# A change to a kernel

A Trainium2 kernel in Tile. Each change is traced through the code before it is run; then its result is given, and at the end why.

## The inputs

From the reference program:

~~~python
kernel_name = 'mk_seq_preln_d1_jaxref_r4_b75da5'
~~~

The reference program's inputs, by name, type and shape:

~~~text
L0_attn_x: float32 [4, 2048, 256]
L0_attn_Wq: float32 [256, 256]
L0_attn_bq: float32 [256]
L0_attn_Wk: float32 [256, 256]
L0_attn_bk: float32 [256]
L0_attn_Wv: float32 [256, 256]
L0_attn_bv: float32 [256]
L0_attn_Wo: float32 [256, 256]
L0_attn_bo: float32 [256]
L0_attn_prior_lambda: float32 []
L0_ffn_wqkv: float32 [2, 256, 1536]
L0_ffn_q_scale: float32 [2, 64]
L0_ffn_k_scale: float32 [2, 64]
L0_ffn_wo: float32 [2, 512, 256]
L0_ffn_ln_g: float32 [2, 256]
L0_ffn_ln_b: float32 [2, 256]
L0_ffn_w1: float32 [2, 256, 1364]
L0_ffn_b1: float32 [2, 1364]
L0_ffn_w2: float32 [2, 682, 256]
L0_ffn_b2: float32 [2, 256]
~~~

## The kernel

This version passes the check below. Parts that the changes do not touch are left out, as marked.

~~~python
from contextlib import ExitStack
from functools import partial
import numpy as np
import concourse.bass as bass
import concourse.tile as tile
from concourse import mybir
from concourse._compat import with_exitstack
F32 = mybir.dt.float32
F32R = mybir.dt.float32r
BF16 = mybir.dt.bfloat16
AF = mybir.ActivationFunctionType
ALU = mybir.AluOpType
AX = mybir.AxisListType
PSUM = bass.MemoryType.PSUM
DRAM = bass.MemoryType.DRAM
P = 128
D = 256
B, N = 4, 2048
NC = N // P
QT = 512
NQT = N // QT
NH, HD = 16, 16
VS = HD + 1
VW = NH * VS + 16
KS, KM = 6 * HD, 6 * HD + 3
LEAD = 21
PLACE_AT = 1
PROJECT_AT, STRIDE, XT_BUFS = 60, 3, 4
REACH = 60
BAND = P + 2 * (REACH - 1)
WIDE = QT
SECOND, TURN = 21, 9
PART, MORE, P1 = 2, 1, 3
ORDER = "s0 s3 d0 d1 x3 s1 x0 e1 e0 w f x1 s2 x2".split()
LOWEST = -3.0e38
DEPTH, LH, LD = 2, 8, 64
INNER = LH * LD
HID = 682
FULL = HID // P
TAIL = HID - FULL * P
TB = 64
NB = 2 * FULL + 1
EPS = 1e-5
SLOTS, FETCH_AT = 32, -70
AT = {
    "spread": (-20, -11, -8),
    "product": (-1, 5, 22),
    "scale": (0, 13),
    "square_sum": (10, 15),
    "rotate": (17, 34),
    "unit": (22, 15, 41),
    "turn": (36, 41),
    "parts": (51, 52, 44, 44),
    "sim": (54, 59, 62, 59),
    "masked": (59, 59, 63, 63),
    "weights": (59, 61, 69, 70),
    "normalize": (73, 77, 75, 77),
    "turn_p": (81, 81, 82, 84),
    "copied": (88, 90, 88, 93),
    "weigh": (93, 99),
    "out": (100, 104, 109, 110),
    "stats": (211, 219),
    "normed": (227, 235, 236, 231),
    "turn_n": (239, 244),
    "high_n": (243, 248),
    "low_n": (257, 254),
    "expand": (257, 259, 261, 262, 269, 272, 273, 285, 295, 299, 305),
    "gate": (269, 270, 273, 279, 282, 282),
    "gelu": (284,),
    "middle": (296, 286, 297, 302, 320, 314),
    "high_m": (297, 306, 308, 309, 320, 329),
    "low_m": (301, 308, 310, 314, 320, 338),
    "contract": (306, 314, 318, 328, 335, 338),
    "before": (332, 324),
    "after": (352, 359),
}
MASKED = -1e30
C_MASK, C_ID = 0, 3 * P
C_BAND = 4 * P
C_ALL = C_BAND + BAND
def host_constants():
    i = np.arange(P)
    out = np.zeros((P, C_ALL), np.float32)
    for at in (0, 2 * P):
        out[:, C_MASK + at : C_MASK + at + P] = np.where(i[None, :] < i[:, None], MASKED, 0.0)
    out[:, C_MASK + P : C_MASK + 2 * P] = np.where(i[None, :] > i[:, None], MASKED, 0.0)
    out[:, C_ID : C_ID + P] = np.eye(P)
    d = np.abs(i[:, None] + (REACH - 1) - np.arange(BAND)[None, :]).astype(np.float32)
    prior = np.zeros_like(d)
    for period, weight, sigma in ((1.0, 0.8, 0.5), (30.0, 0.4, 2.0)):
        prior = prior + np.float32(weight) * np.exp(
            -((d - np.float32(period)) ** 2) / np.float32(2.0 * sigma**2)
        )
    out[:, C_BAND:] = prior
    return out
def rotary_tables():
    half = np.arange(0, LD, 2, dtype=np.float32)
    inv_freq = np.float32(1.0) / np.float32(10000.0) ** (half / np.float32(LD))
    t = np.arange(N, dtype=np.float32)
    freqs = t[:, None] * inv_freq[None, :]
    base = (half + np.float32(0.4 * LD)) / np.float32(1.4 * LD)
    power = (t - np.float32(N // 2)) / np.float32(P // 2)
    scale = base[None, :] ** power[:, None]
    cos, sin = np.cos(freqs), np.sin(freqs)
    out = np.stack([cos * scale, sin * scale, cos / scale, sin / scale], 1).astype(np.float32)
    return np.ascontiguousarray(out.reshape(NC, P, 4, LD // 2).transpose(1, 0, 2, 3))
class Timetable:
    def __init__(self):
        self.runs = {}
        self.slot = 0
    def put(self, slot, piece):
        self.runs.setdefault(slot, []).append(piece)
    def add(self, gen, start, stride=1):
        def piece():
            if next(gen, self) is not self:
                self.put(self.slot + stride, piece)
        self.put(start, piece)
    def run(self, until=None):
        while self.runs and (until is None or self.slot < until):
            for piece in self.runs.pop(self.slot, []):
                piece()
            self.slot += 1
# ... lines 123 to 145 left out
):
    nc = tc.nc
    batches = x.shape[0]
    cp = ctx.enter_context(tc.tile_pool(name="const", bufs=1))
    small = ctx.enter_context(tc.tile_pool(name="small", bufs=4))
    dp = ctx.enter_context(tc.tile_pool(name="dram", bufs=1, space=DRAM))
    cst = cp.tile([P, C_BAND], F32, tag="cst", name="cst")
# ... lines 153 to 155 left out
    nhalf = cp.tile([P, 16], F32, tag="nhalf", name="nhalf")
    nc.gpsimd.memset(nhalf, -0.5)
    def bf16_parts(eng, dst, src, rest):
        eng.tensor_copy(dst[0], src)
        eng.tensor_tensor(rest, src, dst[0], ALU.subtract)
        eng.tensor_copy(dst[1], rest)
        eng.tensor_tensor(dst[2], rest, dst[1], ALU.subtract)
    lw, b1s, b2s, tables = [], [], [], []
    for l in range(DEPTH):
# ... lines 165 to 168 left out
        lw.append({key: dp.tile(v, F32, tag=f"{key}{l}", name=f"{key}{l}") for key, v in w.items()})
        b1s.append(cp.tile([P, NB], F32, tag=f"b1{l}", name=f"b1{l}"))
        b2s.append(cp.tile([P, D], F32, tag=f"b2{l}", name=f"b2{l}"))
        tables.append(dp.tile([P, NC, 4, LD], F32, tag=f"td{l}", name=f"td{l}"))
    def prepare_layers(wp, psum):
        def load(dst, src):
            tc.keep_in_program_order(nc.sync.dma_start(dst, src))
        def staged(width, name):
            return wp.tile([P, width], F32, tag="s", name=f"s_{name}")
        def store(s, dst, at, name):
            width = s.shape[1]
            h = wp.tile([P, width], F32R, tag="h", name=f"h_{name}")
            low = wp.tile([P, width], F32R, tag="l", name=f"l_{name}")
            tc.keep_in_program_order(nc.scalar.copy(h, s))
            tc.keep_in_program_order(
                nc.gpsimd.tensor_tensor(low, s, h.bitcast(F32), ALU.subtract)
            )
            yield
            load(dst[:, 0, at : at + width], h.bitcast(F32))
            load(dst[:, 1, at : at + width], low.bitcast(F32))
        for l in range(DEPTH):
# ... lines 190 to 193 left out
            lb = wp.tile([P, 2, 2], F32, tag="lb", name=f"lb{l}")
            sc = wp.tile([P, 2, LD], F32, tag="sc", name=f"sc{l}")
# ... lines 196 to 292 left out
    def inverse_root(dst, var, least, op):
        nc.vector.tensor_scalar(var, var, least, None, op)
        nc.gpsimd.tensor_tensor(dst, var, nhalf[:, : var.shape[1]], ALU.pow)
    def norm_stats(parts, name, pinned=False):
        n = len(parts)
        mv = small.tile([P, n, 2], F32, tag=f"mv{n}", name=f"mv_{name}")
        for i, pieces in enumerate(parts):
            st = small.tile([P, len(pieces), 6], F32, tag=f"st{len(pieces)}", name=f"st_{name}_{i}")
            for j, piece in enumerate(pieces):
                stats = nc.vector.bn_stats(st[:, j, :], piece)
                if pinned:
                    tc.keep_in_program_order(stats)
            nc.vector.bn_aggr(mv[:, i, :], st)
        var = small.tile([P, n], F32, tag=f"var{n}", name=f"var_{name}")
        nc.vector.tensor_copy(var, mv[:, :, 1])
        rstd = small.tile([P, n], F32, tag=f"rstd{n}", name=f"rstd_{name}")
        inverse_root(rstd, var, EPS, ALU.add)
        return mv, rstd
    def evacuate(h, l, ps):
        nc.scalar.copy(h, ps)
        nc.vector.tensor_tensor(l, ps, h.bitcast(F32), ALU.subtract)
    def dense(ps, lefts, rights, last=True, first=True):
        n = len(lefts)
        for k in range(n):
            (lh, ll), (rh, rl) = lefts[k], rights[k]
            for i, (a, c) in enumerate(((lh, rh), (lh, rl), (ll, rh))):
                nc.tensor.matmul(
                    ps, a, c, start=first and k == 0 and i == 0,
                    stop=last and k == n - 1 and i == 2,
                )
    def rows(t):
        return t.rearrange("c p d -> (c p) d")
    def group(t, g):
        return rows(t)[4 * g * P : (4 * g + 4) * P, :].rearrange("(c p) d -> p c d", p=P)
    def kept(key):
        return [
            dp.tile([NC, P, D], F32, tag=f"{key}{b}", name=f"{key}{b}") for b in range(batches)
        ]
    x1s, fs = kept("x1"), [kept(f"f{l}") for l in range(DEPTH)]
    def attention():
        with ExitStack() as es:
            lp = es.enter_context(tc.tile_pool(name="lw", bufs=2))
            qp = es.enter_context(tc.tile_pool(name="ap", bufs=2))
            vp = es.enter_context(tc.tile_pool(name="av", bufs=1))
            ep = es.enter_context(tc.tile_pool(name="ae", bufs=10))
            sp = es.enter_context(tc.tile_pool(name="as", bufs=3))
            kp = es.enter_context(tc.tile_pool(name="ak", bufs=1))
            op = es.enter_context(tc.tile_pool(name="ao", bufs=2))
            hp = es.enter_context(tc.tile_pool(name="ah", bufs=1))
            xp = es.enter_context(tc.tile_pool(name="ax", bufs=2))
            p1 = es.enter_context(tc.tile_pool(name="p1", bufs=P1, space=PSUM))
            p2 = es.enter_context(tc.tile_pool(name="p2", bufs=7 - P1, space=PSUM))
            pacc = es.enter_context(tc.tile_pool(name="pa", bufs=1, space=PSUM))
            def psum(name):
                return p2.tile([P, 512], F32, tag="ps", name=name)
            def load_x(b, g, queue=nc.gpsimd):
                t = xp.tile([P, 4, D], F32, tag="x", name=f"x{b}_{g}")
                queue.dma_start(t, group(x[b].rearrange("(c p) d -> c p d", p=P), g))
                return t
            x_first = hp.tile([P, NC, D], F32, tag="oall", name="x_first")
            def load_first(g):
                nc.sync.dma_start(
                    x_first[:, 4 * g : 4 * g + 4], group(x[0].rearrange("(c p) d -> c p d", p=P), g)
                )
            load_first(0)
            bqk_sb = hp.tile([P, 2, 2], F32, tag="bqk", name="bqk_sb")
            nc.sync.dma_start(bqk_sb, bqk)
            load_first(1)
            w = hp.tile([P, 2, 4, 2, D], F32R, tag="w", name="aw")
            def load_w(i):
                s = op.tile([P, 2, D], F32, tag="o", name=f"ws{i}")
                nc.sync.dma_start(s, wqkvo[i].rearrange("(k p) f -> p k f", p=P))
                scale = 1.0 if i else 0.25
                nc.scalar.activation(w[:, 0, i], s, AF.Copy, scale=scale)
                nc.vector.scalar_tensor_tensor(
                    w[:, 1, i], s, scale, w[:, 0, i].bitcast(F32), ALU.mult, ALU.subtract
                )
# ... lines 370 to 373 left out
            ident_b = hp.tile([P, P], BF16, tag="idb", name="ident_b")
            nc.vector.tensor_copy(ident_b, ident)
            lam_sb = hp.tile([P, 1], F32, tag="lam", name="lam_sb")
# ... lines 377 to 379 left out
            for i in range(2):
                v = vp.tile([P, NC, VW], F32, tag=f"v{i}", name=f"v{i}")
                vs.append((v, v[:, :, : NH * VS].rearrange("p c (h d) -> p c h d", d=VS)))
            kds = [
                kp.tile([P, N // 2], BF16, tag=f"kd{i}", name=f"kd{i}") for i in range(2)
            ]
            for i in range(3):
                t = kp.tile([P, N], BF16, tag=f"ks{i}", name=f"ks{i}")
                kst.append(t)
            scratch = [
                [
                    [dp.tile([3, P, N], BF16, tag=f"sc{i}{m}{b}", name=f"sc{i}{m}_{b}") for m in range(2)]
# ... lines 392 to 395 left out
            scratch_d = [
                [dp.tile([3, P, N // 2], BF16, tag=f"sd{m}{b}", name=f"sd{m}_{b}") for m in range(2)]
                for b in range(batches)
            ]
            scratch_k = [
                [dp.tile([P, QT], F32, tag=f"sk{m}{g}", name=f"sk{m}{g}") for g in range(NQT)]
# ... lines 402 to 404 left out
            def normed(b, g):
# ... lines 406 to 410 left out
                neg = small.tile([P, 4], F32, tag="nmean", name=f"nmean_{b}_{g}")
# ... lines 412 to 420 left out
                t = xts[b, g] = [
                    xp.tile([P, 2, QT], F32R, tag=f"xT{i}", name=f"xT{i}_{b}_{g}", bufs=XT_BUFS)
# ... lines 423 to 432 left out
            def project_qk(b, i, m, g):
# ... lines 434 to 443 left out
                if b or m:
                    part = qp.tile([P, 3, QT], BF16, tag="part", name=f"part_{name}", bufs=PART)
                    rest = qp.tile([P, QT], F32, tag="rest", name=f"rest_{name}")
                    stored = [(slice(0, 3), part)]
                    part = [part[:, a] for a in range(3)]
                else:
                    stored = [
                        (at, ep.tile([P, 2, QT], BF16, tag="e", name=f"part{n}_{name}")[:, : at.stop - at.start])
# ... lines 452 to 454 left out
                    rest = ep.tile([P, QT], F32, tag="e", name=f"rest_{name}")
                    if i:
                        keys[g] = op.tile([P, QT], F32, tag="o", name=f"keys{g}")
# ... lines 458 to 473 left out
            def differences(b, m, i):
                name = f"{b}_{m}_{i}"
                dst = scratch_d[b][m][:, :, i * QT : (i + 1) * QT].rearrange("a p t -> p a t")
                if b or m:
                    left = qp.tile([P, QT], F32, tag="kb", name=f"kl_{name}", bufs=1)
                    right = qp.tile([P, QT], F32, tag="rest", name=f"kr_{name}")
# ... lines 480 to 482 left out
                    part = qp.tile([P, 3, QT], BF16, tag="part", name=f"partd_{name}", bufs=PART)
# ... lines 484 to 487 left out
                else:
                    left, right = keys.pop(2 * i), keys.pop(2 * i + 1)
                    parts = [
                        ep.tile([P, 2, QT], BF16, tag="e", name=f"partd{n}_{name}") for n in range(2)
# ... lines 492 to 535 left out
            def load_head(h):
                b, own = divmod(h, NH)
                m, r = own // 8, slice((own % 8) * HD, (own % 8 + 1) * HD)
                q = qst[h] = sp.tile([P, N], BF16, tag="qs", name=f"qs_{h}")
# ... lines 540 to 551 left out
            def load_differences(h, cols):
                b, own = divmod(h, NH)
                m, r = own // 8, slice((own % 8) * HD, (own % 8 + 1) * HD)
                at = 0
                for n in (3, 2, 1):
                    nc.sync.dma_start(
                        kds[h % 2][at : at + n * HD, cols], scratch_d[b][m][:n, r, cols]
                    )
                    at += n * HD
            def in_band(first, at):
                off = at * P - (REACH - 1)
                lo, hi = max(first, off), min(first + QT, off + BAND)
                return lo - first, hi - first, lo - off, hi - off
            tops, negs = {}, {}
            def by_band(qc, kt):
                at = WIDE + kt * QT - qc * P
                first = WIDE - (REACH - 1)
                return wide[:, at : at + QT] if first - QT < at < first + BAND else None
            mores = {}
            def chunk(u):
                return (u + TURN) % NC
            def apart(u, half):
                return any(by_band(chunk(u), 2 * half + i) is not None for i in range(2))
            def products(u, kt, keys):
                h, qc = u // NC, chunk(u)
                if h not in tops:
                    tops[h] = small.tile([P, NC, 4], F32, tag="tops", name=f"tops_{h}")
                    nc.gpsimd.memset(tops[h], LOWEST)
                ps = p1.tile([P, QT], F32, tag="s1", name=f"s1_{u}_{kt}")
                nc.tensor.matmul(
                    ps, qst[h][:KS, qc * P : (qc + 1) * P], keys, start=True, stop=True
                )
                return ps
            def tile_max(u, kt):
                h, qc = u // NC, chunk(u)
                ps = products(u, kt, kst[h % 3][:KS, kt * QT : (kt + 1) * QT])
                top = tops[h][:, qc, kt : kt + 1]
                prior = by_band(qc, kt)
                if prior is None:
                    nc.vector.tensor_reduce(top, ps, AX.X, ALU.max)
                else:
                    nc.vector.tensor_tensor_reduce(
                        ps, ps, prior, 1.0, LOWEST, ALU.add, ALU.max, top
                    )
            def right_max(u, half):
                if apart(u, half):
                    return tile_max(u, 2 * half + 1)
                ps = products(u, 2 * half + 1, kds[u // NC % 2][:KS, half * QT : (half + 1) * QT])
                more = mores[u, half] = ep.tile([P, QT], F32, tag="more", name=f"more_{u}", bufs=MORE)
                nc.scalar.activation(more, ps, AF.Relu)
            def left_max(u, half):
                if apart(u, half):
                    return tile_max(u, 2 * half)
                h, qc = u // NC, chunk(u)
                kt = 2 * half
                ps = products(u, kt, kst[h % 3][:KS, kt * QT : (kt + 1) * QT])
                more = mores.pop((u, half))
                nc.vector.tensor_tensor_reduce(
                    more, ps, more, 1.0, LOWEST, ALU.add, ALU.max, tops[h][:, qc, kt : kt + 1]
                )
            def negate(h):
                neg = small.tile([P, NC], F32, tag="neg", name=f"neg_{h}")
                nc.vector.tensor_reduce(neg, tops.pop(h), AX.X, ALU.max, negate=True)
                part = negs[h] = small.tile([P, 3, NC], BF16, tag="negp", name=f"negp_{h}")
                rest = small.tile([P, NC], F32, tag="negr", name=f"negr_{h}")
                bf16_parts(nc.vector, [part[:, i] for i in range(3)], neg, rest)
            def place_max(h):
                part = negs.pop(h)
                pt = p2.tile([P, 2 * QT], BF16, tag="ps", name=f"mt_{h}")
                nc.tensor.transpose(pt[: 3 * NC, :P], part.rearrange("p a c -> p (a c)"), ident_b)
                row = small.tile([3 * NC, P], BF16, tag="row", name=f"row_{h}")
                nc.scalar.copy(row, pt[: 3 * NC, :P])
                nc.sync.dma_start(
                    qst[h][KS:KM, :], row
                )
            es_, sums, accs, outs = {}, {}, {}, {}
            def by_dve(s, j):
                lo, hi = in_band(j * QT, s % NC)[:2]
                return lo < hi
            def score(s, j):
                h, kc = divmod(s, NC)
                q, k = qst[h], kst[h % 3]
                ps = sums[s, j] = psum(f"s2_{s}_{j}")
                lo, hi, blo, bhi = in_band(j * QT, kc)
                nc.tensor.matmul(
                    ps, k[:KM, kc * P : (kc + 1) * P], q[:KM, j * QT : (j + 1) * QT],
                    start=True, stop=True,
                )
                if by_dve(s, j):
                    nc.vector.tensor_tensor(ps[:, lo:hi], ps[:, lo:hi], band[:, blo:bhi], ALU.add)
            def weights(s, j):
                e = es_[s, j] = ep.tile([P, QT], F32, tag="e", name=f"e_{s}_{j}")
                nc.scalar.activation(e, sums.pop((s, j)), AF.Exp)
            def weigh(s):
                h, kc = divmod(s, NC)
                b, own = divmod(h, NH)
                if kc == 0:
                    accs[h] = pacc.tile([P, QT], F32, tag="acc", name=f"acc_{h}")
# ... lines 650 to 655 left out
                if kc == NC - 1:
                    del qst[h]
                    o = outs[h] = op.tile([P, QT], F32, tag="o", name=f"o_{h}")
                    nc.scalar.copy(o, accs.pop(h))
            o_all = {}
            def normalize(h):
                b, own = divmod(h, NH)
                if own == 0:
                    o_all[b] = hp.tile([P, NC, D], F32, tag="oall", name=f"oall{b}")
# ... lines 665 to 671 left out
                inv = small.tile([P, NC, 1], F32, tag="inv", name=f"inv_{h}")
# ... lines 673 to 680 left out
            def residual(b):
# ... lines 682 to 684 left out
                def fetch(g):
                    t = x1s_[g] = load_x(b, g, queue)
                    tc.keep_in_program_order(
                        nc.gpsimd.tensor_tensor(
                            t, t, bo_sb.unsqueeze(1).to_broadcast([P, 4, D]), ALU.add
                        )
                    )
                fetch(0)
                for g in range(4):
# ... lines 694 to 698 left out
                    oT = [
                        xp.tile([P, 2, QT], F32R, tag=f"xT{i}", name=f"oT{i}_{b}_{g}", bufs=XT_BUFS)
# ... lines 701 to 728 left out
                    neg = small.tile([P, 4], F32, tag="nmean", name=f"nmeanf_{b}_{g}")
                    nc.vector.tensor_scalar(neg, mv[:, :, 0], -1.0, None, ALU.mult)
                    f = xp.tile([P, 4, D], F32, tag="f", name=f"f_{b}_{g}", bufs=1)
# ... lines 732 to 743 left out
            def later(instruction):
                tc.keep_in_program_order(instruction)
# ... lines 746 to 764 left out
            bv_sb = hp.tile([P, D], F32, tag="bv", name="bv_sb")
            nc.sync.dma_start(bv_sb, bv.partition_broadcast(P))
            bo_sb = hp.tile([P, D], F32, tag="bo", name="bo_sb")
            nc.sync.dma_start(bo_sb, bo.partition_broadcast(P))
            band = hp.tile([P, BAND], F32, tag="band", name="band")
            nc.sync.dma_start(band, consts[:, C_BAND:])
            nc.vector.tensor_scalar(band, band, lam_sb, None, ALU.mult)
            wide = hp.tile([P, 2 * QT + P], BF16, tag="wide", name="wide")
            first = WIDE - (REACH - 1)
            later(nc.gpsimd.memset(wide[:, :first], 0.0))
            later(nc.gpsimd.memset(wide[:, first + BAND :], 0.0))
            nc.vector.tensor_copy(wide[:, first : first + BAND], band)
            for t in kst:
                later(nc.gpsimd.memset(t[KS:KM, :], 1.0))
            units = NH * NC
            total = batches * units
            fillers = Timetable()
            fillers.add(projections(0, ("v",)), 0)
            fillers.add(projections(0, ("second",)), SECOND, 2)
            fillers.add(prepare_layers(lp, psum), 24)
            for b in range(batches):
                if b:
                    fillers.add(projections(b, ("first", "second", "v")), (b - 1) * units + PROJECT_AT, STRIDE)
                fillers.add(residual(b), (b + 1) * units + LEAD + 3)
            es.enter_context(tc.manual_schedule(engines={mybir.EngineType.PE, mybir.EngineType.Activation, mybir.EngineType.DVE}))
            for t in range(total + LEAD + 3):
                s = t - LEAD
                if t < total and t % NC == 11 and t // NC + 1 < batches * NH:
                    load_head(t // NC + 1)
                    load_differences(t // NC + 1, slice(0, N // 2))
                tiles = range(NQT) if 0 <= s < total else ()
                early = [j for j in tiles if by_dve(s, j)]
                order = early + [j for j in tiles if j not in early]
                for step in ORDER:
                    what, i = step[0], int(step[1:] or 0)
                    if what in "de" and t < total:
                        half = int(apart(t, 0)) ^ i
                        if what == "d":
                            right_max(t, half)
                        else:
                            left_max(t, half)
                    elif what == "s" and tiles: score(s, order[i])
                    elif what == "x" and tiles: weights(s, order[i])
                    elif what == "f": fillers.run(t + 1)
                    elif what == "w" and 0 <= s - 1 < total: weigh(s - 1)
                h, at = divmod(t - NC, NC)
                if 0 <= h < batches * NH and at == 0:
                    negate(h)
                if 0 <= h < batches * NH and at == PLACE_AT:
                    place_max(h)
                h, at = divmod(s - NC - 1, NC)
                if 0 <= h < batches * NH and at == 0:
                    normalize(h)
            fillers.run()
    def local_layers():
        with ExitStack() as es:
            def pool(name, bufs, **kwargs):
                return es.enter_context(
                    tc.tile_pool(name=name, bufs=bufs, reuse_waits="tile", **kwargs)
                )
            w1p, tp, fp, wp, w2p = (
                pool("fw1", 1), pool("ft", 2), pool("f", 1), pool("fw", 2), pool("fw2", 1)
            )
            pp, pq = pool("fp", 6, space=PSUM), pool("fpq", 2, space=PSUM)
            def psum(name):
                banks = pq if name.startswith("qkv_") else pp
                return banks.tile([P, 512], F32, tag="ps", name=name)
            qst = [fp.tile([P, 2, 4, P], F32R, tag=f"q{i}", name=f"lq{i}") for i in range(2)]
            kst = fp.tile([P, 2, 2, 2, 4, P], F32R, tag="k", name="lk")
            own = (slice(0, LD), slice(LD, P))
            ws = {}
            def load(l, keys):
                for key in keys:
                    src = lw[l][key]
                    p = w1p if key in "qkv" else w2p
                    t = p.tile(list(src.shape), F32R, tag=f"w{key}", name=f"w{key}_{l}")
                    read = nc.sync.dma_start(t.bitcast(F32), src)
                    if key not in "qkv":
                        tc.keep_in_program_order(read)
                    ws[l, key] = t
            fgs, shs, state = {}, {}, {}
            tt = Timetable()
            def put(at, key, pieces):
                assert len(pieces) == len(AT[key]), key
                for slot, piece in zip(AT[key], pieces):
                    tt.put(at + slot, piece)
            def each(f, n):
                return [partial(f, i) for i in range(n)]
            def fetch(l, b, g):
                name = f"{l}_{b}_{g}"
                t = fgs[l, b, g] = tp.tile([P, 4, D], F32, tag="fg", name=f"fg_{name}", bufs=4)
                nc.sync.dma_start(t, group(fs[l][b], g))
                sh = shs[l, b, g] = tp.tile([P, 4, P], F32, tag="sha", name=f"sha_{name}")
                flat = rows(fs[l][b])
                first = 4 * g * P - 1
                if g:
                    nc.sync.dma_start(
                        sh, flat[first : first + 4 * P, P:].rearrange("(c p) d -> p c d", p=P)
                    )
                else:
                    nc.gpsimd.memset(sh[0:1, 0, :], 0.0)
                    nc.sync.dma_start(sh[1:, 0, :], flat[: P - 1, P:])
                    nc.sync.dma_start(
                        sh[:, 1:, :],
                        flat[P - 1 : 4 * P - 1, P:].rearrange("(c p) d -> p c d", p=P),
                    )
            def low(dst, src, h):
                nc.vector.tensor_tensor(dst, src, h.bitcast(F32), ALU.subtract)
            def project(at, l, b, c):
                name = f"{l}_{b}_{c}"
                s = state[l, b, c] = {}
                m = {}
                def start():
                    m["ht"] = [
                        tp.tile([P, 2, P], F32R, tag=f"ht{i}", name=f"ht{i}_{name}")
                        for i in range(2)
                    ]
                    ps = m["hps"] = psum(f"ht_{name}").rearrange("p (k t) -> p k t", t=P)[:, :2]
                    g, i = divmod(c, 4)
                    for k in range(2):
                        src = shs[l, b, g][:, i, :] if k else fgs[l, b, g][:, i, :P]
                        nc.tensor.transpose(ps[:, k], src, ident)
                    m["tb"] = tp.tile([P, 4, LD], F32, tag="tb", name=f"tb_{name}")
                    nc.sync.dma_start(m["tb"], tables[l][:, c])
                put(at, "spread", [
                    start,
                    lambda: nc.scalar.copy(m["ht"][0], m["hps"]),
                    lambda: low(m["ht"][1], m["hps"], m["ht"][0]),
                ])
                def product(i):
                    wt = ws[l, "qkv"[i]].rearrange("p a (k f) -> p a k f", k=2)
                    ps = m["ps", i] = psum(f"qkv_{name}_{i}")
                    dense(
                        ps,
                        [[m["ht"][a][:, k] for a in range(2)] for k in range(2)],
                        [[wt[:, a, k] for a in range(2)] for k in range(2)],
                    )
                put(at, "product", each(product, 3))
                def scale(i):
                    if i == 0:
                        s["r"] = tp.tile([P, 2, LH, LD], F32, tag="r", name=f"r_{name}", bufs=2)
                        m["ss"] = small.tile([P, 2 * LH], F32, tag="ss", name=f"ss_{name}")
                    sq = m["sq", i] = tp.tile(
                        [P, LH, LD], F32, tag="sq", name=f"sq_{name}_{i}", bufs=1
                    )
                    t = m["t", i] = tp.tile([P, LH, LD], F32, tag="t", name=f"t_{name}_{i}", bufs=1)
                    src = m["ps", i].rearrange("p (h d) -> p h d", h=LH)
                    nc.scalar.activation(sq, src, AF.Square)
                    for dst, n in ((s["r"][:, i], 2 * i), (t, 2 * i + 1)):
                        nc.vector.tensor_tensor(
                            dst, src, m["tb"][:, n : n + 1, :].to_broadcast([P, LH, LD]), ALU.mult
                        )
                def square_sum(i):
                    nc.vector.tensor_reduce(
                        m["ss"][:, i * LH : (i + 1) * LH], m["sq", i], AX.X, ALU.add
                    )
                def rotate(i):
                    r4 = s["r"][:, i].rearrange("p h (s d) -> p h s d", s=2)
                    t4 = m["t", i].rearrange("p h (s d) -> p h s d", s=2)
                    for half, op in ((0, ALU.subtract), (1, ALU.add)):
                        nc.gpsimd.tensor_tensor(
                            r4[:, :, half, :], r4[:, :, half, :], t4[:, :, 1 - half, :], op
                        )
                put(at, "scale", each(scale, 2))
                put(at, "square_sum", each(square_sum, 2))
                put(at, "rotate", each(rotate, 2))
                def copy_v():
                    s["v"] = tp.tile([P, INNER], F32, tag="lv", name=f"lv_{name}", bufs=4)
                    nc.scalar.copy(s["v"], m["ps", 2])
                def root():
                    m["rn"] = small.tile([P, 2 * LH], F32, tag="rn", name=f"rn_{name}")
                    inverse_root(m["rn"], m["ss"], 1e-24, ALU.max)
                def unit():
                    s["rn"] = small.tile([P, LH], F32, tag="rn8", name=f"rn8_{name}")
                    nc.vector.tensor_scalar(s["rn"], m["rn"][:, :LH], 8.0, None, ALU.mult)
                    nc.vector.tensor_tensor(
                        s["r"][:, 1], s["r"][:, 1],
                        m["rn"][:, LH:].unsqueeze(2).to_broadcast([P, LH, LD]), ALU.mult,
                    )
                put(at, "unit", [copy_v, root, unit])
            def attend(at, l, b, c):
                name = f"{l}_{b}_{c}"
                s = state[l, b, c]
                m = {}
                q, slot = qst[c % 2], c % 2
                k = kst[:, :, :, slot]
                def turn(i):
                    flat = s["r"][:, i].rearrange("p h d -> p (h d)")
                    ps = psum(f"{'qk'[i]}t_{name}")
                    for pair in range(4):
                        cols = slice(pair * P, (pair + 1) * P)
                        nc.tensor.transpose(ps[:, cols], flat[:, cols], ident)
                    m["t", i] = ps.rearrange("p (a t) -> p a t", a=4)
                def high_q():
                    for par in range(2):
                        nc.scalar.copy(q[own[par], par], m["t", 0][own[par]])
                def low_q():
                    for par in range(2):
                        r, other = own[par], own[1 - par]
                        low(q[other, par], m["t", 0][r], q[r, par])
                def high_k():
                    for par in range(2):
                        nc.scalar.copy(k[own[par], par, 0], m["t", 1][own[par]])
                def low_k():
                    for par in range(2):
                        r, other = own[par], own[1 - par]
                        low(k[r, par, 1], m["t", 1][r], k[r, par, 0])
                        nc.sync.dma_start(k[other, par].bitcast(F32), k[r, par].bitcast(F32))
# ... lines 973 to 977 left out
                def product(pair):
                    ps = m["ps", pair] = psum(f"sim_{name}_{pair}").rearrange(
                        "p (a t) -> p a t", a=2
                    )
                    for par in range(2):
                        for part in range(2):
                            nc.tensor.matmul(
                                ps[:, par, :width], q[:, par, pair, :],
                                kst[:, par, part, windows, pair, :], start=part == 0, stop=part == 1,
                            )
                def masked(pair):
                    if pair == 0:
                        s["p"] = wp.tile([P, LH, 2 * P], F32, tag="sim", name=f"sim_{name}")
                        for key in ("top", "sums", "inv"):
                            m[key] = small.tile([P, LH], F32, tag=f"l{key}", name=f"{key}_{name}")
# ... lines 993 to 999 left out
                        hs = slice(2 * pair - 2, 2 * pair + 2)
                        nc.vector.scalar_tensor_tensor(
                            m["top"][:, hs], m["top"][:, hs], -1.0, s["rn"][:, hs],
                            ALU.mult, ALU.mult,
                        )
                def weights(pair):
                    for h in (2 * pair, 2 * pair + 1):
                        w = s["p"][:, h, :width]
                        nc.scalar.activation(
                            w, w, AF.Exp, bias=m["top"][:, h : h + 1],
                            scale=s["rn"][:, h : h + 1], accum_out=m["sums"][:, h : h + 1],
                        )
                def normalize(pair):
                    if pair % 2 == 0:
                        hs = slice(2 * pair, 2 * pair + 4)
                        nc.vector.reciprocal(m["inv"][:, hs], m["sums"][:, hs])
                    hs = slice(2 * pair, 2 * pair + 2)
                    w = s["p"][:, hs, :width]
                    nc.gpsimd.tensor_tensor(
                        w, w, m["inv"][:, hs].unsqueeze(2).to_broadcast([P, 2, width]), ALU.mult
                    )
                put(at, "sim", each(product, 4))
                put(at, "masked", each(masked, 4))
                put(at, "weights", each(weights, 4))
                put(at, "normalize", each(normalize, 4))
            def gather(at, l, b, c):
                name = f"{l}_{b}_{c}"
                s = state[l, b, c]
                m = {}
                ks = (0, 1) if c else (0,)
                def turn(pair):
                    ps = m["ps", pair] = psum(f"pT_{name}_{pair}").rearrange(
                        "p (a k t) -> p a k t", a=2, k=2
                    )
                    for par in range(2):
                        for k in ks:
                            nc.tensor.transpose(
                                ps[:, par, k, :],
                                s["p"][:, 2 * pair + par, k * P : (k + 1) * P],
                                ident,
                            )
                def copied(pair):
                    pT = m["pT", pair] = wp.tile(
                        [P, 2, 2, P], F32, tag="pT", name=f"pT_{name}_{pair}", bufs=4
                    )
                    copy = nc.vector.tensor_copy if pair % 2 else nc.scalar.copy
                    copy(pT[:, :, : len(ks), :], m["ps", pair][:, :, : len(ks), :])
                def weigh(half):
                    if half == 0:
                        m["po"] = psum(f"po_{name}").rearrange("p (a t) -> p a t", a=4)
                    for pair in (2 * half, 2 * half + 1):
                        for k in ks:
                            v = state[l, b, c if k == c % 2 else c - 1]["v"]
                            for par in range(2):
                                h = 2 * pair + par
                                nc.tensor.matmul(
                                    m["po"][par * LD : (par + 1) * LD, pair, :],
                                    v[:, h * LD : (h + 1) * LD],
                                    m["pT", pair][:, par, k, :],
                                    start=k == 0,
                                    stop=k == ks[-1],
                                )
                put(at, "turn_p", each(turn, 4))
                put(at, "copied", each(copied, 4))
                put(at, "weigh", each(weigh, 2))
                def high_o():
                    m["oT"] = [
                        wp.tile([P, 4, P], F32R, tag=f"oT{i}", name=f"oT{i}_{name}", bufs=1)
                        for i in range(2)
                    ]
                    nc.scalar.copy(m["oT"][0], m["po"])
                def out_product():
                    wt = ws[l, "wo"].rearrange("p a (k f) -> p a k f", k=4)
                    m["lo"] = psum(f"lo_{name}")[:, :D]
                    dense(
                        m["lo"],
                        [[m["oT"][a][:, k] for a in range(2)] for k in range(4)],
                        [[wt[:, a, k] for a in range(2)] for k in range(4)],
                    )
                def add():
                    own = fgs[l, b, c // 4][:, c % 4, :]
                    nc.vector.tensor_tensor(own, own, m["lo"], ALU.add)
                    state.pop((l, b, c - 1), None)
                put(at, "out", [high_o, lambda: low(m["oT"][1], m["po"], m["oT"][0]), out_product, add])
            def glu(at, l, b, g):
                name = f"{l}_{b}_{g}"
                m = {}
                def shift():
                    f = m["f"] = fgs[l, b, g]
                    sh = m["sh"] = wp.tile([P, 4, P], F32, tag="shg", name=f"shg_{name}", bufs=1)
                    if g:
                        before = fgs.pop((l, b, g - 1))
                        nc.sync.dma_start(sh[0:1, 0, :], before[P - 1 :, 3, P:])
                    else:
                        nc.gpsimd.memset(sh[0:1, 0, :], 0.0)
                    nc.sync.dma_start(sh[1:, :, :], f[: P - 1, :, P:])
                    nc.sync.dma_start(sh[0:1, 1:, :], f[P - 1 :, :3, P:])
                def stats():
                    m["mv"], m["rstd"] = norm_stats(
                        [[m["f"][:, i, :P], m["sh"][:, i, :]] for i in range(4)], f"l{name}"
                    )
                put(at, "stats", [shift, stats])
                def normed(i):
                    if i == 0:
                        m["hn"] = [
                            wp.tile([P, 4, P], F32, tag="gate", name=f"hn{k}_{name}", bufs=FULL + 1)
                            for k in range(2)
                        ]
                    for k, src in enumerate((m["f"][:, i, :P], m["sh"][:, i, :])):
                        nc.vector.tensor_scalar(
                            m["hn"][k][:, i, :], src, m["mv"][:, i, 0:1], m["rstd"][:, i : i + 1],
                            ALU.subtract, ALU.mult,
                        )
                put(at, "normed", each(normed, 4))
                def turn(k):
                    if k == 0:
                        m["ht"] = [
                            wp.tile([P, 2, QT], F32R, tag=f"gt{i}", name=f"gt{i}_{name}", bufs=1)
                            for i in range(2)
                        ]
                    ps = m["t", k] = psum(f"hnt_{name}_{k}")
                    for i in range(4):
                        nc.tensor.transpose(ps[:, i * P : (i + 1) * P], m["hn"][k][:, i, :], ident)
                def high_t(k):
                    nc.scalar.copy(m["ht"][0][:, k], m["t", k])
                def low_t(k):
                    low(m["ht"][1][:, k], m["t", k], m["ht"][0][:, k])
                put(at, "turn_n", each(turn, 2))
                put(at, "high_n", each(high_t, 2))
                put(at, "low_n", each(low_t, 2))
                b1 = b1s[l]
                order = list(range(FULL, NB)) + list(range(FULL))
                def expand(n):
                    w1 = ws[l, "w1"].rearrange("p a (k c f) -> p a k c f", k=2, f=P)
                    ps = m["ps", n] = psum(f"w1_{name}_{order[n]}")
                    dense(
                        ps,
                        [[w1[:, a, k, order[n], :] for a in range(2)] for k in range(2)],
                        [[m["ht"][a][:, k] for a in range(2)] for k in range(2)],
                    )
                gates = []
                def gate(i):
                    t = wp.tile([P, QT], F32, tag="gate", name=f"gate_{name}_{i}", bufs=FULL + 1)
                    nc.scalar.activation(
                        t, m["ps", i], AF.Identity, bias=b1[:, FULL + i : FULL + i + 1]
                    )
                    gates.append(t)
                def gelu():
                    tail = wp.tile([P, QT], F32, tag="res", name=f"gatel_{name}")
                    for t in gates[:FULL]:
                        nc.scalar.activation(t, t, AF.Gelu)
                    nc.scalar.activation(tail[TB:], gates[FULL][:TB], AF.Gelu)
                    gates.append(tail)
                put(at, "expand", each(expand, NB))
                put(at, "gate", each(gate, FULL + 1))
                put(at, "gelu", [gelu])
                def middle(i):
                    t = gates[i]
                    if i < FULL:
                        nc.vector.scalar_tensor_tensor(
                            t, m["ps", FULL + 1 + i], b1[:, i : i + 1], t, ALU.add, ALU.mult
                        )
                    else:
                        nc.vector.tensor_tensor(t[TB:], t[TB:], gates[FULL + 1][TB:], ALU.mult)
                def high_m(i):
                    mid = m["mid", i] = [
                        wp.tile([P, QT], F32R, tag=f"mid{a}", name=f"mid{a}_{name}_{i}")
                        for a in range(2 if i < FULL else 1)
                    ]
                    r = slice(0 if i < FULL else TB, P)
                    nc.scalar.copy(mid[0][r], gates[i][r])
                def low_m(i):
                    t, mid = gates[i], m["mid", i]
                    if i < FULL:
                        nc.gpsimd.tensor_tensor(mid[1], t, mid[0].bitcast(F32), ALU.subtract)
                    else:
                        nc.gpsimd.tensor_tensor(
                            mid[0][:TB], t[TB:], mid[0][TB:].bitcast(F32), ALU.subtract
                        )
                def contract(i):
                    w2 = ws[l, "w2"].rearrange("p a (k f) -> p a k f", k=FULL + 1)
                    mid = m["mid", i]
                    if i == 0:
                        m["sum"] = [
                            psum(f"w2{n}_{name}").rearrange("p (a d) -> p a d", a=2)
                            for n in range(2)
                        ]
                    for t in range(4):
                        tok = slice(t * P, (t + 1) * P)
                        ps = m["sum"][t // 2][:, t % 2, :]
                        if i < FULL:
                            dense(
                                ps, [[a[:, tok] for a in mid]], [[w2[:, a, i] for a in range(2)]],
                                first=i == 0 and t % 2 == 0, last=False,
                            )
                        else:
                            for a in range(2):
                                nc.tensor.matmul(
                                    ps, mid[0][:, tok], w2[:, a, i], start=False,
                                    stop=t % 2 == 1 and a == 1,
                                )
                put(at, "middle", each(middle, FULL + 1))
                put(at, "high_m", each(high_m, FULL + 1))
                put(at, "low_m", each(low_m, FULL + 1))
                put(at, "contract", each(contract, FULL + 1))
                def before(i):
                    c = slice(2 * i, 2 * i + 2)
                    res = m["res", i] = wp.tile([P, 2, D], F32, tag="res", name=f"res_{name}_{i}")
                    nc.gpsimd.tensor_tensor(
                        res, m["f"][:, c, :], b2s[l].unsqueeze(1).to_broadcast([P, 2, D]), ALU.add
                    )
                    if l == DEPTH - 1:
                        x1 = wp.tile([P, 2, D], F32, tag="shg", name=f"x1_{name}_{i}", bufs=1)
                        nc.sync.dma_start(x1, group(x1s[b], g)[:, c, :])
                        nc.gpsimd.tensor_tensor(res, res, x1, ALU.add)
                def after(i):
                    c, res = slice(2 * i, 2 * i + 2), m["res", i]
                    nc.vector.tensor_tensor(res, res, m["sum"][i], ALU.add)
                    if l == DEPTH - 1:
                        dst = out[b].rearrange("(c p) d -> c p d", p=P)
                    else:
                        dst = fs[l + 1][b]
                    nc.sync.dma_start(group(dst, g)[:, c, :], res)
                put(at, "before", each(before, 2))
                put(at, "after", each(after, 2))
            load(0, ("q", "k", "v"))
            steps = [(l, b, c) for l in range(DEPTH) for b in range(batches) for c in range(NC)]
            for step, (l, b, c) in enumerate(steps):
                at = SLOTS * (step + 1)
                if b == 0 and c == 0:
                    if l:
                        tt.put(at + AT["spread"][0], partial(load, l, ("q", "k", "v")))
                    tt.put(at + AT["turn"][0], partial(load, l, ("wo",)))
                    tt.put(at + AT["stats"][0] - 20, partial(load, l, ("w1", "w2")))
                if c % 4 == 0:
                    tt.put(max(0, at + FETCH_AT), partial(fetch, l, b, c // 4))
                project(at, l, b, c)
                attend(at, l, b, c)
                gather(at, l, b, c)
                if c % 4 == 0:
                    glu(at, l, b, c // 4)
            tt.run()
    attention()
    local_layers()
def arrange(inputs):
    a = {k: np.asarray(v) for k, v in inputs.items()}
    def attn(name):
        return a[f"L0_attn_{name}"]
    def ffn(name):
        return a[f"L0_ffn_{name}"]
    def columns(v):
        return v.reshape(2, P).T
    arrays = {
        "x": attn("x"),
        "consts": host_constants(),
        "rotary": rotary_tables(),
        "lam": attn("prior_lambda").reshape(1),
        "wqkvo": np.stack([attn(f"W{n}").T for n in "qkvo"]),
        "bqk": np.stack([columns(attn("bq")), columns(attn("bk"))], 1),
        "bv": attn("bv"),
        "bo": attn("bo"),
        "l_wqkv": ffn("wqkv"),
        "l_qs": ffn("q_scale"),
        "l_ks": ffn("k_scale"),
        "l_wo": ffn("wo"),
        "l_g": ffn("ln_g"),
        "l_b": ffn("ln_b"),
        "l_w1": ffn("w1"),
        "l_b1": ffn("b1"),
        "l_w2": ffn("w2"),
        "l_b2": ffn("b2"),
    }
    return {k: np.ascontiguousarray(v) for k, v in arrays.items()}
def kernel(**inputs):
    import concourse.bacc as _bacc
    from concourse.bass_utils import run_bass_kernel_spmd as _run
    arrays = arrange(inputs)
    nc = _bacc.Bacc("TRN2", target_bir_lowering=False, num_devices=1)
    args = [
        nc.dram_tensor(f"in_{k}", v.shape, mybir.dt.from_np(v.dtype), kind="ExternalInput").ap()
        for k, v in arrays.items()
    ]
    args.append(nc.dram_tensor("out_0", (B, N, D), F32, kind="ExternalOutput").ap())
    with tile.TileContext(nc) as tc:
        encoder_kernel(tc, *args)
    r = _run(nc, [{f"in_{k}": v for k, v in arrays.items()}], core_ids=[0])
    return r.results[0]["out_0"]
~~~

## The check

Each version is built for the chip and then run in the instruction-level simulator with its race detector on. The run must end, and the outputs must be finite and agree with the reference within bounds. A version can fail by a data race, a semaphore race, a deadlock, NaN or inf, wrong values, a read of memory that it has not written, or a refusal by the build. The simulator fills memory that was never written with NaN and refuses most reads of bytes that still belong to an earlier tile. Tile gives a tile its slot at its first write; tiles of one tag take their slots in the order in which the code first writes them, while other ready work may be reordered; a deadlock over slots is found when the kernel is built. The race detector takes semaphore waits and drains, with what follows from them, as order. Queue order serves between TensorE's matmuls and transposes, except in the row-tile case below; on another engine it does not order a compute instruction's write after an earlier compute instruction's read, whatever the distance. It also counts as data races, when nothing orders them, two engines on one PSUM bank and 32-partition quadrant, reads included; two matmuls from different row tiles of one tiling mode into one bank and quadrant; and two Pool instructions in which different Q7 cores both read or both write the same 16 partitions, the cores being counted from each operand's start partition. A wait on an engine's compute instruction covers its earlier compute instructions. Most reads of SBUF or PSUM bytes last written under another tensor's name are refused, padding included.

## Change 1, to the kernel above

~~~diff
--- before.py
+++ after.py
@@ -1222,6 +1222,9 @@
                     nc.sync.dma_start(group(dst, g)[:, c, :], res)
                 put(at, "before", each(before, 2))
                 put(at, "after", each(after, 2))
+            es.enter_context(
+                tc.manual_schedule(engines={mybir.EngineType.PE, mybir.EngineType.Activation, mybir.EngineType.DVE})
+            )
             load(0, ("q", "k", "v"))
             steps = [(l, b, c) for l in range(DEPTH) for b in range(batches) for c in range(NC)]
             for step, (l, b, c) in enumerate(steps):
~~~

### Trace

1. The diff has one hunk. `es.enter_context(tc.manual_schedule(engines={PE, Activation, DVE}))` is entered in `local_layers` after the pools and the definitions, before `load(0, ...)` and the `steps` loop. It changes no buffer, shape, index or arithmetic. It touches the order of TensorE, ScalarE and VectorE work, hence slot handover in `pp` (6 PSUM banks, tag `ps`), `pq` (2 banks) and the SBUF tags.

2. Legality and data. The same call with the same three engines stands in `attention`, whose `with ExitStack()` has ended before `local_layers()` starts, so the two regions do not nest. Each tile is still written before it is read in code order. No new operand or read arises, and space is unchanged.

3. What the code order is. `Timetable.run` emits slot by slot. Within a slot the order is that of the `put` calls, so an earlier step comes first. Steps are `SLOTS` = 32 apart and `glu` recurs every 128. With the three engines kept in this order, a PE first write waiting for a bank can be served only by ACT or DVE instructions whose queue predecessors can finish. Question: does a bank wait ever close a circle?

4. `pp` lifetimes per step (offset from `at`), which repeat modulo 32:
   - `ht` -20 to -8, i.e. 12 to 24
   - turned q from 36, freed by 52, i.e. 4 to 20; turned k 9 to 12. The put of "parts" is left out; whichever pair takes which entry, one of the two lives until 52 and the other ends by 44.
   - `pT_0..3` begin at 81, 81, 82, 84, i.e. 17, 17, 18, 20; copied at 88, 90, 88, 93
   - `sim_0` begins at 54, i.e. 22
   - `po` 93 to 104 and `lo` 109 to 110, i.e. ended by 8 and 14

   Without `glu` the count reaches exactly 6 at 20 and again at 22, so it fits. `pq` holds `qkv_` 0 over -1 to 0, 1 over 5 to 13 and 2 at 22, so it fits too.

5. `glu` on top, offsets from its own `at`. With `order`, `expand` n = 0..6 runs at 257, 259, 261, 262, 269, 272, 273. `gate` frees n = 0..5 at 269, 270, 273, 279, 282, 282. After slot 272 (mod 16) the live tiles are the q/k turn, `ht`, and n2, n3, n4, n5: six, so `pp` is full.

6. PE order from there: slot 273 `expand(6)`, `turn_p` 0, `turn_p` 1; slot 274 `turn_p` 2; slot 276 `turn_p` 3; slot 278 `sim_0`, then `product(2)` of the next step. `sim_0` goes first because its step called `put` earlier. Six new banks are needed before `product(2)` can issue.

7. ACT order: `gate(2)` 273, the high copy of the turn by 275, the `ht` copy 277, then `copy_v` at 278, and only then `gate(3)` 279, `copied(0)` and `copied(2)` 280, `gate(4)` and `gate(5)` 282. `copy_v` reads `m["ps", 2]`, which `product(2)` writes.

8. Banks freed before `copy_v`: n2 by `gate(2)`, the turn by its high and low, `ht` by its copy and the DVE `low` at 280. That is three, serving `expand(6)`, `turn_p` 0 and `turn_p` 1. `turn_p` 2 then needs a fourth.

9. Can DVE supply it? `copied(1)` at 282 would free `pT_1`, but its SBUF `pT` tile must be first written after those of `copied(0)` and `copied(2)`, which sit behind `copy_v`. Even if that rule is set aside, this serves only `turn_p` 2. DVE's next bank releases are `masked(0)` and `masked(1)` at 283, which read the tiles of `sim_0` and `sim_1`, still without a bank; `copied(3)` at 285 reads `turn_p` 3's own tile, also without one. n3, n4, n5 and `pT_0` all wait on ACT behind `copy_v`.

10. The circle: `turn_p` 2 (or 3) waits for a bank, the banks wait for ACT work behind `copy_v`, `copy_v` waits for `product(2)`, and `product(2)` stands behind `turn_p` on PE. The Trainium skill's TensorE page lets the engine pull only weight loads ahead and keeps matmuls in program order, so the chip does not undo this.

11. The earlier place, slots 244 to 246, is similar: `hnt` 0 and 1 plus `pT_0..3` hold six banks when `sim_0` comes, with `product(2)` behind it and `copy_v` ahead of `copied(0)`. There only the `pT` order rule closes the circle. Before the change the scheduler could let `product(2)`, which uses `pq`, or the gates go ahead.

12. SBUF tags need no further search. `res`, for example, fits: the tail is last read at 314, before the `before` at 332.

13. Ranking: the slot circle occurs in the first `glu` on every schedule that honours the fixed order, and the build meets it before any value or race matters. The forecast is a deadlock found while slots are given out. What remains uncertain is how strictly the builder holds the manual order.

Verdict before the run: it deadlocks (chance of passing: 6 in 100).

### Result

The version deadlocked.

~~~text
DeadlockException: Deadlock detected!
Tile wq_1_57183 (needed by I-57184, InstDMACopy from kernel.py::841) is waiting for a slot of tag 'wq' of pool 'fw1' (bufs=1); all of that tag's slots are held by wq_0_41933.
Tile wk_1_57185 (needed by I-57186, InstDMACopy from kernel.py::841) is waiting for a slot of tag 'wk' of pool 'fw1' (bufs=1); all of that tag's slots are held by wk_0_41935.
Tile wv_1_57187 (needed by I-57188, InstDMACopy from kernel.py::841) is waiting for a slot of tag 'wv' of pool 'fw1' (bufs=1); all of that tag's slots are held by wv_0_41937.
Tile fg_0_1_0_44745 (needed by I-44746, InstDMACopy from kernel.py::856) is waiting for a slot of tag 'fg' of pool 'ft' (bufs=4); all of that tag's slots are held by fg_0_0_0_41939, fg_0_0_1_42088, fg_0_0_2_42787, fg_0_0_3_43738.
Tile sha_0_1_0_44747 (needed by I-44748, InstMemset from kernel.py::865) is waiting for a slot of tag 'sha' of pool 'ft' (bufs=2); all of that tag's slots are held by sha_0_0_2_42789, sha_0_0_3_43740.
Tile tb_0_0_10_43615 (needed by I-43616, InstDMACopy from kernel.py::888) is waiting for a slot of tag 'tb' of pool 'ft' (bufs=2); all of that tag's slots are held by tb_0_0_8_43130, tb_0_0_9_43361.
Tile sim_0_0_6_0_43197 (needed by I-43198, InstMatmult from kernel.py::984) is waiting for a slot of tag 'ps' of pool 'fp' (bufs=6); all of that tag's slots are held by hnt_0_0_0_0_43155, hnt_0_0_0_1_43184, pT_0_0_5_0_43164, pT_0_0_5_1_43169, pT_0_0_5_2_43176, pT_0_0_5_3_43189.
If the tiles on a line above must be live at the same time, raise bufs= for their tag or give some of them another tag.
  line 1286, in kernel: with tile.TileContext(nc) as tc:
~~~

## Trying a fix

Step 11 found this place: sim_0_0_6_0 waits for tag ps of pool fp, held by hnt_0_0_0_0, hnt_0_0_0_1 and pT_0_0_5_0 to pT_0_0_5_3. The Activation entry pins copied(0) behind copy_v, so only that entry must go.

~~~diff
--- before.py
+++ after.py
@@ -1224,5 +1224,5 @@
                 put(at, "after", each(after, 2))
             es.enter_context(
-                tc.manual_schedule(engines={mybir.EngineType.PE, mybir.EngineType.Activation, mybir.EngineType.DVE})
+                tc.manual_schedule(engines={mybir.EngineType.PE, mybir.EngineType.DVE})
             )
             load(0, ("q", "k", "v"))
~~~

With ScalarE free, copied(0), copied(2) and the gates can pass copy_v and return banks while TensorE waits. Recounted with PE and DVE in code order, the expand and contract stretches then stay within six banks. high_m(3) at 309, waiting for contract(1) at 314 over a mid0 slot, no longer holds up copied(0). The risk is a VectorE instruction whose left-out dependency closes another circle; t with one buffer waits only for the unpinned Pool rotate. Chance of passing: 77 in 100.

The patched version passed the check.

The run confirms that the build and the check pass with PE and DVE in code order and ScalarE free; it was not run on a chip. It does not test the forecast's count of six banks, nor the claim that high_m(3) would have blocked copied(0). The patch cures the fault and adds no order. It gives up the part of the change that fixed ScalarE's order. It shows that taking out that entry is enough, not that it is the only cure; moving slots in `AT` was not tried.

## Why change 1 failed

The rule comes from the check's slot text and the code: with the order of both engines concerned fixed, the instructions that can free a slot of the tag may not all stand behind one that waits, through another engine, for work queued after the instruction that needs the slot. Before the change, `local_layers` fixed none of the three engines, so other ready work could go ahead and return banks. The patched version keeps that freedom on ScalarE alone, and it was enough.

On a chip. The build stops while the instructions are being ordered, so no program exists and nothing reaches a chip.

The trace in hindsight. Step 11 decided it: its count of six holders at slots 244 to 246 of the first `glu` matches the message. The main argument, steps 5 to 10, concerns `expand` and `gate` about 32 slots later; the build stopped before that, so that circle is not run. Its counts stand on recount: six live tiles after 272, six banks needed before `product(2)`. Step 11's place rested on the first-write order of the `pT` tag, and the stop there fits it. The release slots of the q and k turns in steps 4 and 7 rested partly on left-out lines. Step 12 is too strong in saying that the SBUF tags need no further search. By the printed slots, `high_m(3)` at 309 needs the `mid0` slot that `contract(1)` at 314 frees. On PE that matmul stands behind `turn_p` 2 and 3, which wait for banks whose release lies behind `high_m(3)` on ACT. The build stopped before this circle too, so it is not run. The result settles step 13's doubt: the order is held strictly enough to deadlock. The patched version frees ScalarE, on which both circles ran, while PE and DVE stay in code order.

To carry over. When engines are put in fixed program order over code that relied on reordering, count the live buffers of each PSUM and SBUF tag per emitted slot. At each full point, check that the instructions that free a buffer do not all stand behind one that waits, through another engine, for work queued after the blocked instruction.
